# A change to a kernel

A Trainium2 kernel in raw Bass. Each change is traced through the code before it is run; then its result is given, and at the end why.

## The inputs

From the reference program:

~~~python
kernel_name = 'mk_perceiver_d2_seqx_r8_9d4441'
~~~

The reference program's inputs, by name, type and shape:

~~~text
x: float32 [128, 32, 128]
ctx_1024: float32 [128, 257, 128]
L0_xattn_Wk: float32 [128, 128]
L0_xattn_Wv: float32 [128, 128]
L0_xattn_bv: float32 [128]
L0_xattn_Wq: float32 [128, 128]
L0_xattn_bq: float32 [128]
L0_xattn_Wo: float32 [128, 128]
L0_xattn_bo: float32 [128]
L0_attn_Wq: float32 [128, 128]
L0_attn_bq: float32 [128]
L0_attn_Wk: float32 [128, 128]
L0_attn_bk: float32 [128]
L0_attn_Wv: float32 [128, 128]
L0_attn_bv: float32 [128]
L0_attn_Wpos: float32 [128, 128]
L0_attn_Wf: float32 [128, 128]
L0_attn_bf: float32 [128]
L0_attn_u: float32 [16, 8]
L0_attn_v: float32 [16, 8]
L0_attn_gamma: float32 [128]
L0_attn_beta: float32 [128]
L0_ffn_Wg: float32 [128, 8]
L0_ffn_alpha: float32 [8]
L0_ffn_ln_w: float32 [8, 128]
L0_ffn_ln_b: float32 [8, 128]
L0_ffn_fc1_w: float32 [8, 128, 512]
L0_ffn_fc1_b: float32 [8, 512]
L0_ffn_fc2_w: float32 [8, 512, 128]
L0_ffn_fc2_b: float32 [8, 128]
L1_xattn_Wq: float32 [128, 128]
L1_xattn_Wk: float32 [128, 128]
L1_xattn_Wv: float32 [128, 128]
L1_xattn_Wo: float32 [128, 128]
L1_xattn_bo: float32 [128]
L1_attn_w_q: float32 [128, 128]
L1_attn_w_k: float32 [128, 32]
L1_attn_w_v: float32 [128, 32]
L1_attn_w_o: float32 [128, 128]
L1_attn_norm_w: float32 [128]
L1_ffn_router_w: float32 [8, 128]
L1_ffn_w1: float32 [8, 128, 512]
L1_ffn_w2: float32 [8, 512, 128]
~~~

## The kernel

This version passes the check below. Parts that the changes do not touch are left out, as marked.

~~~python
from contextlib import ExitStack
import numpy as np
import concourse.bass as bass
from concourse import mybir
from concourse.alu_op_type import AluOpType as ALU
F32 = mybir.dt.float32
I32 = mybir.dt.int32
U32 = mybir.dt.uint32
ACT = mybir.ActivationFunctionType
AX = mybir.AxisListType
DS = bass.ds
P = 128
# ... lines 13 to 17 left out
HALF = TILES // 2
# ... lines 19 to 22 left out
E, F, FC = 8, 512, 4
# ... lines 24 to 77 left out
class Tile:
    def __init__(self, step, p, stage, halves=HALF, unroll=2):
        self.half, self.par, self.unroll = step + (p - stage) // unroll, (p - stage) % unroll, unroll
        self.two = self.par % 2
        self.known = isinstance(step, int)
        self.live = not self.known or 0 <= self.half < halves
# ... lines 84 to 86 left out
    def cols(self, width=P):
        return DS(self.n * width, width) if not self.known else slice(self.n * width, (self.n + 1) * width)
# ... lines 89 to 92 left out
    def past(self, back=1):
        return not self.known or self.n >= back
    def unit(self, u, back=0, each=16):
        return self.n * each + u + 1 - back
    def past_unit(self, u, back, each=16):
        return not self.known or self.n * each + u >= back
    def before(self, back=1, each=1):
        return (self.n + 1 - back) * each
def over_tiles(eng, stages, work, halves=HALF, unroll=2):
    if unroll > 2:
        halves = halves * 2 // unroll
    lag = -(-stages // unroll)
    first = lag + 1
    for step in range(first):
        for p in range(unroll):
            work(lambda s, a=step, b=p: Tile(a, b, s, halves, unroll))
    with eng.Fori(first, halves) as step:
        for p in range(unroll):
            work(lambda s, a=step, b=p: Tile(a, b, s, halves, unroll))
    for step in range(halves, halves + lag):
        for p in range(unroll):
            work(lambda s, a=step, b=p: Tile(a, b, s, halves, unroll))
class Tail:
# ... lines 116 to 146 left out
    def pool_all(self, pool):
# ... lines 148 to 153 left out
        for out, a, b in self.forms:
            for dst, x, y, op in ((f, mv[:, :, 1], a, ALU.mult), (f, f, b, ALU.add), (out[:, :], f, C_POW, ALU.pow)):
                if step:
                    pool.wait_ge(self.pool_step, step)
                nc.gpsimd.tensor_tensor(dst, x, const(y), op).then_inc(self.pool_step, 1)
                step += 1
        nc.gpsimd.tensor_tensor(m.MEAN[:, :], mv[:, :, 0], const(C_ONES), ALU.mult).then_inc(self.pool_step, 1)
    def pool(self, pool, t):
# ... lines 162 to 167 left out
        for out, a, b in self.forms:
            r = self.rstd[:, 0:1]
            for n, (dst, x, y, op) in enumerate(((r, mv[:, 1:2], a, ALU.mult), (r, r, b, ALU.add),
                                                 (out[:, t.cols(1)], r, C_POW, ALU.pow))):
                nc.gpsimd.tensor_tensor(dst, x, m.const[:, y:y + 1], op).then_inc(self.pool_step, 1)
# ... lines 173 to 183 left out
def setup_pass(m):
# ... lines 185 to 196 left out
    with nc.Block() as block:
        @block.sync
        def _(sp):
# ... lines 200 to 202 left out
            for dst, src in loads:
                sp.dma_start(dst, src).then_inc(loaded, 16)
# ... lines 205 to 208 left out
        def _(pe):
# ... lines 210 to 216 left out
            for n, (vec, wt, row) in enumerate(bias):
                dst = m.ps[2 + n][:, 0:D]
                if vec:
                    k = m.colidx[vec]
                    mm(dst, m.cols[:, k:k + 1].broadcast_to([D, P]), ws[wt][:, :], start=True, stop=False)
                mm(dst, ones_row, m.rows[0:1, row * D:(row + 1) * D], start=not vec, stop=True).then_inc(folded, 1)
# ... lines 223 to 225 left out
        def _(dve):
# ... lines 227 to 235 left out
            for n, dst in enumerate((m.b0, m.bA, m.bX)):
                nc.vector.tensor_copy(dst[:, :], m.ps[2 + n][:, 0:D]).then_inc(evac, 1)
# ... lines 238 to 248 left out
def cross_one_head(m):
# ... lines 250 to 260 left out
    with ExitStack() as own, nc.Block() as block:
# ... lines 262 to 271 left out
        def bank_read(pe, a, b, read_a, read_b):
            if a.known and not a.live:
# ... lines 274 to 279 left out
        def _(sp):
# ... lines 281 to 287 left out
            over_tiles(sp, 2, work)
        @block.tensor
        def _(pe):
# ... lines 291 to 354 left out
            over_tiles(pe, STAGES, work)
        @block.scalar
        def _(act):
# ... lines 358 to 407 left out
            over_tiles(act, STAGES, work)
        @block.vector
        def _(dve):
# ... lines 411 to 421 left out
                    nc.vector.tensor_reduce(nmax[:, t.par:t.par + 1], ps[3 + t.par][:, 0:CTX], AX.X, ALU.max,
                                            negate=True).then_inc(s["maxed"], 1)
                t = at(3)
                if t.live:
                    dve.wait_ge(s["pT_ps"], t.nth())
                    if t.past(2):
                        dve.wait_ge(s["o_ps"], t.before(2))
                    nc.vector.tensor_copy(pT[:85, t.par, 2, :], ps[5][:85, 2 * P:3 * P])
                    nc.vector.tensor_copy(pT[:KC, t.par, 0:2, :], ps[5][:KC, 0:2 * P]).then_inc(s["pT"], 1)
                    if t.past(2):
                        dve.wait_ge(s["o"], t.before(2))
                    nc.vector.reciprocal(recip[:, t.par:t.par + 1], total[:, t.par:t.par + 1]).then_inc(s["recip"], 1)
                t = at(6)
                if t.live:
                    dve.wait_ge(s["y_ps"], t.nth())
                    dve.wait_ge(s["xb"], t.nth())
                    nc.vector.tensor_tensor(m.X[:, t.cols()], ps[7][:, 0:D], xb[:, t.par, :],
                                            ALU.add).then_inc(tail.x_new, 1)
                    tail.dve(dve, t)
                t = at(7)
                if t.live:
                    dve.wait_ge(tail.pool_step, t.nth(tail.steps))
                    if t.past(2):
                        dve.wait_ge(s["z2T_ps"], t.before(2))
                    normed(m, z2[:, t.par, :], t, m.RN).then_inc(s["z2"], 1)
            over_tiles(dve, STAGES, work)
        @block.gpsimd
        def _(pool):
            def work(at):
                t = at(4)
                if t.live:
                    if t.past(2):
                        pool.wait_ge(tail.x_new, t.before(2))
                    nc.gpsimd.tensor_tensor(xb[:, t.par, :], m.X[:, t.cols()], m.b0[:, :], ALU.add).then_inc(s["xb"], 1)
                t = at(6)
                if t.live:
                    tail.pool(pool, t)
                t = at(2)
                if t.live:
                    if t.past(2):
                        pool.wait_ge(s["o_ps"], t.before(2))
                    pool.dma_start(ctxN[:, t.par], m.ctxN_dram[DS(t.n, 1)].rearrange(
                        "a p (b c d) -> p (a b) c d", b=B4, c=3)).then_inc(rows_in[t.par], 16)
            over_tiles(pool, STAGES, work)
def relative_scores(m):
    nc, ps = m.nc, m.ps
    done, moved, stored = m.sem("p3_done"), m.sem("p3_moved"), [m.sem(f"p3_stored{n}") for n in range(4)]
    moved_a = m.sem("p3_moved_a")
    with ExitStack() as own, nc.Block() as block:
        rows = own.enter_context(nc.sbuf_tensor("p3_rows", [P, 4, H * LEN], F32))
        @block.tensor
        def _(pe):
            for i in range(LEN):
                if i >= 8:
                    pe.wait_ge(moved_a if i % 2 else moved, (i - 8) // 2 + 1)
                bank = ps[i % 8][:, :].rearrange("p (h j) -> p h j", j=LEN)
                last = nc.tensor.matmul(bank[:, :, 0:i + 1], m.QV[:, i::LEN], m.ptab[:, :, LEN - i:LEN + 1],
                                        start=True, stop=(i == LEN - 1))
                if i < LEN - 1:
                    last = nc.tensor.matmul(bank[:, :, i + 1:LEN], m.QV[:, i + 1::LEN], m.ptab[:, :, 0:LEN - 1 - i],
                                            start=False, stop=True)
                last.then_inc(done, 1)
        @block.vector
        def _(dve):
            for i in range(0, LEN, 2):
                dve.wait_ge(done, i + 1)
                if i >= 4:
                    dve.wait_ge(stored[i % 4], 16 * (i // 4))
                nc.vector.tensor_copy(rows[:, i % 4, :], ps[i % 8][:, :]).then_inc(moved, 1)
        @block.scalar
        def _(act):
            for i in range(1, LEN, 2):
                act.wait_ge(done, i + 1)
                if i >= 4:
                    act.wait_ge(stored[i % 4], 16 * (i // 4))
                nc.scalar.activation(rows[:, i % 4, :], ps[i % 8][:, :], ACT.Copy).then_inc(moved_a, 1)
        @block.sync
        def _(sp):
            for i in range(LEN):
                sp.wait_ge(moved_a if i % 2 else moved, i // 2 + 1)
# ... lines 502 to 507 stand in the diff
        "z", "zT_ps", "zT", "qk_ps", "v_ps", "q", "k", "v", "k_dve", "k_pool", "scores", "summed", "maxed",
        "shifted", "probs", "pT_ps", "pT", "o_ps", "recip", "o", "oT_ps", "oT", "y_ps", "xb", "zres", "ones",
        "experts_in", "b1_ps", "scaled")}
    bd_in = [m.sem(name + "_bd_in_a"), m.sem(name + "_bd_in_b")]
    tail = Tail(m, name, [sinks(m, "z")] + ([sinks(m, "ln")] if relative else []))
    ident = c[:, C_ID:C_ID + P]
    col = lambda n: m.cols[:, m.colidx[n]:m.colidx[n] + 1]
    scale = float(D if relative else HD) ** -0.5
    STAGES = 5
    BY_DVE = 3 if relative else 2
    BY_POOL = B4 - BY_DVE
    with ExitStack() as own, nc.Block() as block:
        sb = lambda n, shape: own.enter_context(nc.sbuf_tensor(name + "_" + n, shape, F32))
        z, qT, kT = (sb(n, [P, 2, P]) for n in ("z", "qT", "kT"))
        zT4 = sb("zT4", [P, 2, B4, H4, LEN])
        k_all = sb("k_all", [P, 2, B4, H, LEN])
        v_all = sb("v_all", [P, 2, B4 * G, H4, HD + 1])
        bd = sb("bd", [P, 2, H * LEN])
        score, prob = sb("score", [P, 2, H * LEN]), sb("prob", [P, 2, H * LEN])
        mx, recip = sb("mx", [P, 2, H]), sb("recip", [P, 2, H])
        pT = sb("pT", [P, 2, G, P])
        o, oT, xb, zres = (sb(n, [P, 2, P]) for n in ("o", "oT", "xb", "zres"))
        wq = m.w["Wq_a" if relative else "w_q"][:, :]
        if relative:
            wk, wv = m.w["Wk_a"][:, :], m.w["Wv_a"][:, :]
        else:
            wk, wv = m.w["w_k"][:, :], m.w["w_v"][:, :]
        wo = m.w["Wf" if relative else "w_o"][:, :]
        rope = c[:, C_ROPE:C_ROPE + LEN].unsqueeze(1).broadcast_to([P, B4, LEN])
        by_seq = lambda ap: ap.rearrange("p (b i) -> p b i", i=LEN)
        by_head = lambda ap: ap.rearrange("p (h j) -> p h j", j=LEN)
        @block.sync
        def _(sp):
            def work(at):
                t = at(2)
                if t.live:
                    if t.past(2):
# ... lines 545 to 557 stand in the diff
                t = at(3)
                if t.live:
                    pe.wait_ge(s["q"], t.nth())
                    pe.wait_ge(s["k_dve"], t.nth(BY_DVE))
                    pe.wait_ge(s["k_pool"], t.nth(BY_POOL))
                    if t.past(2):
                        pe.wait_ge(s["summed"], t.before(2))
                    for b in range(B4):
                        last = nc.tensor.matmul(ps[3 + t.par][b * LEN:(b + 1) * LEN, :],
                                                qT[:, t.par, b * LEN:(b + 1) * LEN], k_all[:, t.par, b],
                                                start=True, stop=True, tile_position=(0, b * LEN))
                    last.then_inc(s["scores"], 1)
                t = at(1)
                if t.live:
                    pe.wait_ge(s["zT"], t.nth())
                    if t.past():
                        pe.wait_ge(s["q"], t.before())
                        pe.wait_ge(s["k"], t.before())
                    nc.tensor.matmul(ps[1][:, 0:P], wq, zT4[:, t.par, :, 0, :], start=True, stop=True)
                    nc.tensor.matmul(ps[1][:, P:2 * P], wk, zT4[:, t.par, :, 0, :], start=True, stop=True).then_inc(s["qk_ps"], 1)
                t = at(4)
                if t.live:
                    pe.wait_ge(s["probs"], t.nth())
                    if t.past():
                        pe.wait_ge(s["pT"], t.before())
                    for g in range(G):
                        last = nc.tensor.transpose(ps[5][:, g * P:(g + 1) * P], prob[:, t.par, g * P:(g + 1) * P], ident)
                    last.then_inc(s["pT_ps"], 1)
                t = at(2)
                if t.live:
                    if t.past():
                        pe.wait_ge(s["v"], t.before(1, H4))
                    for b in range(B4):
                        last = nc.tensor.matmul(ps[2][:, b * D:(b + 1) * D], zT4[:, t.par, b], wv, start=True, stop=True)
                    last.then_inc(s["v_ps"], 1)
                t = at(5)
                if t.live:
                    pe.wait_ge(s["o"], t.nth())
                    if t.past():
                        pe.wait_ge(tail.x_new, t.before())
                    nc.tensor.transpose(ps[7][:, P:2 * P], o[:, t.par, :], ident).then_inc(s["oT_ps"], 1)
                t = at(4)
                if t.live:
                    pe.wait_ge(s["pT"], t.nth())
                    pe.wait_ge(s["v"], t.nth(H4))
                    if t.past():
                        pe.wait_ge(s["o"], t.before())
                    for b in range(B4):
                        for g in range(G):
                            w = H4 * (HD + 1)
                            last = nc.tensor.matmul(ps[6][b * LEN:(b + 1) * LEN, g * w:(g + 1) * w],
                                                    pT[:, t.par, g, b * LEN:(b + 1) * LEN],
                                                    v_all[:, t.par, b * G + g], start=True, stop=True,
                                                    tile_position=(0, b * LEN))
                    last.then_inc(s["o_ps"], 1)
                t = at(5)
                if t.live:
                    pe.wait_ge(s["oT"], t.nth())
                    nc.tensor.matmul(ps[7][:, 0:D], oT[:, t.par, :], wo, start=True, stop=True).then_inc(s["y_ps"], 1)
                t = at(0)
                if t.live:
                    pe.wait_ge(s["z"], t.nth())
                    if t.past():
                        pe.wait_ge(s["zT"], t.before())
# ... lines 622 to 628 stand in the diff
                            last = nc.tensor.matmul(ps[0][:, k:k + 1], m.w1[:, k * P:(k + 1) * P], m.ln_b[:, e:e + 1],
                                                    start=True, stop=True)
                        last.then_inc(s["b1_ps"], 1)
            over_tiles(pe, STAGES, work)
        @block.scalar
        def _(act):
            def work(at):
                t = at(1)
                if t.live and relative:
                    act.wait_ge(s["qk_ps"], t.nth())
                    if t.past(2):
                        act.wait_ge(s["scores"], t.before(2))
                    nc.scalar.activation(qT[:, t.par, :], ps[1][:, 0:P], ACT.Identity,
                                         bias=m.bqu[:, 0:1]).then_inc(s["q"], 1)
                    if t.past(2):
                        act.wait_ge(s["k_dve"], t.before(2, BY_DVE))
                        act.wait_ge(s["k_pool"], t.before(2, BY_POOL))
                    nc.scalar.activation(kT[:, t.par, :], ps[1][:, P:2 * P], ACT.Identity,
                                         bias=col("bk_a")).then_inc(s["k"], 1)
                t = at(4)
                if t.live:
                    act.wait_ge(s["pT_ps"], t.nth())
                    if t.past(2):
                        act.wait_ge(s["o_ps"], t.before(2))
                    nc.scalar.activation(pT[:, t.par], ps[5][:, :].rearrange("p (g n) -> p g n", g=G),
                                         ACT.Copy).then_inc(s["pT"], 1)
                t = at(5)
                if t.live:
                    act.wait_ge(s["oT_ps"], t.nth())
                    if t.past(2):
                        act.wait_ge(s["y_ps"], t.before(2))
                    nc.scalar.activation(oT[:, t.par, :], ps[7][:, P:2 * P], ACT.Copy).then_inc(s["oT"], 1)
                t = at(2)
                if t.live:
                    act.wait_ge(s["v_ps"], t.nth())
                    act.wait_ge(s["ones"], 3)
                    if t.past(2):
                        act.wait_ge(s["o_ps"], t.before(2))
                    for h in range(H4):
                        rows = slice(h * LEN, (h + 1) * LEN)
                        nc.scalar.activation(v_all[rows, t.par, :, h, 0:HD],
                                             ps[2][rows, :].rearrange("p (n h d) -> p n h d", h=H4, d=HD)[:, :, h, :],
                                             ACT.Copy).then_inc(s["v"], 1)
                t = at(0)
                if t.live:
                    act.wait_ge(s["zT_ps"], t.nth())
                    if t.past(2):
                        act.wait_ge(s["v_ps"], t.before(2))
                    four = by_seq(ps[0][:, 0:P]).unsqueeze(2).broadcast_to([P, B4, H4, LEN])
                    if relative:
                        nc.scalar.activation(zT4[:, t.par], four, ACT.Identity, scale=col("gamma"),
                                             bias=col("beta")).then_inc(s["zT"], 1)
                    else:
                        nc.scalar.activation(zT4[:, t.par], four, ACT.Copy,
                                             scale=col("norm_w")).then_inc(s["zT"], 1)
                t = at(3)
                if t.live:
                    act.wait_ge(s["shifted"], t.nth())
                    if t.past(2):
                        act.wait_ge(s["pT_ps"], t.before(2))
                    nc.scalar.activation(prob[:, t.par, :], score[:, t.par, :], ACT.Exp, scale=scale).then_inc(s["probs"], 1)
                t = at(1)
                if relative and t.known and t.n in range(TILES, TILES + E // 2):
                    for e in range(2 * (t.n - TILES), 2 * (t.n - TILES) + 2):
                        act.wait_ge(s["b1_ps"], e + 1)
                        w = m.w1[:, e * F:(e + 1) * F]
                        nc.scalar.activation(w, w, ACT.Copy, scale=m.ln_w[:, e:e + 1]).then_inc(s["scaled"], 1)
            over_tiles(act, STAGES, work)
        @block.vector
        def _(dve):
            def spread(t, b):
                return nc.vector.tensor_tensor(
                    k_all[:, t.par, b], kT[:, t.par, b * LEN:(b + 1) * LEN].unsqueeze(1).broadcast_to([P, H, LEN]),
                    c[:, C_M16:C_M16 + H].unsqueeze(2).broadcast_to([P, H, LEN]), ALU.mult)
            nc.vector.memset(v_all[:, :, :, :, :], 0.0).then_inc(s["ones"], 1)
            dve.wait_ge(s["ones"], 1)
            for par in range(2):
                nc.vector.tensor_copy(v_all[:, par, :, :, HD], c[:, C_M4P:C_M4P + H4].unsqueeze(1).broadcast_to(
                    [P, B4 * G, H4])).then_inc(s["ones"], 1)
            def work(at):
# ... lines 709 to 770 left out
            over_tiles(dve, STAGES, work)
            if relative:
                dve.wait_ge(s["b1_ps"], E)
                nc.vector.tensor_tensor(m.bias[:, :].rearrange("p (e f) -> p e f", e=E)[:, :, D:D + FC],
                                        ps[0][:, 0:E * FC].rearrange("p (e f) -> p e f", f=FC),
                                        m.b1[:, :].rearrange("p (e f) -> p e f", f=FC), ALU.add).then_inc(s["scaled"], 1)
        @block.gpsimd
        def _(pool):
# ... lines 779 to 782 left out
                    if t.past(2):
                        pool.wait_ge(s["scores"], t.before(2))
                    for b in range(BY_DVE, B4):
                        nc.gpsimd.tensor_tensor(
                            k_all[:, t.par, b],
                            kT[:, t.par, b * LEN:(b + 1) * LEN].unsqueeze(1).broadcast_to([P, H, LEN]),
                            c[:, C_M16:C_M16 + H].unsqueeze(2).broadcast_to([P, H, LEN]), ALU.mult).then_inc(s["k_pool"], 1)
                t = at(3)
                if t.live:
                    pool.wait_ge(s["maxed"], t.nth())
                    sc = by_head(score[:, t.par, :])
                    nc.gpsimd.tensor_tensor(sc, sc, mx[:, t.par, :].unsqueeze(2).broadcast_to([P, H, LEN]),
                                            ALU.subtract).then_inc(s["shifted"], 1)
                t = at(6)
                if t.live:
                    tail.pool(pool, t)
                t = at(4)
                if t.live:
                    if t.past(2):
                        pool.wait_ge(tail.x_new, t.before(2))
                    if relative:
                        more = m.bA[:, :]
                    else:
                        pool.wait_ge(s["zres"], t.nth())
                        more = zres[:, t.par, :]
                    nc.gpsimd.tensor_tensor(xb[:, t.par, :], m.X[:, t.cols()], more, ALU.add).then_inc(s["xb"], 1)
            over_tiles(pool, STAGES + 1, work)
def relative_attention(m):
    self_attention(m, "p4", True)
def causal_attention(m):
    self_attention(m, "p8", False)
def cross_many_heads(m):
    nc, ps, c = m.nc, m.ps, m.const
    LAST = 2 * P
    s = {n: m.sem("p6_" + n) for n in (
        "z", "zT_ps", "zT", "q_ps", "q", "k_ps", "k", "v_ps", "v", "scores", "last", "maxed", "shifted", "mT_ps", "mT",
        "p_last", "sT", "probs", "sums_ps", "masked", "halves", "recip", "oT", "y_ps", "xb", "zeroed")}
    ctx_in = [m.sem("p6_ctx_in_a"), m.sem("p6_ctx_in_b")]
    vl_in = [m.sem("p6_vl_in_a"), m.sem("p6_vl_in_b")]
    experts_in = m.sem("p6_experts_in")
    y_in, added = [m.sem("p6_y_in_a"), m.sem("p6_y_in_b")], m.sem("p6_added")
    tail = Tail(m, "p6", [sinks(m, "z"), sinks(m, "rms")])
    ident = c[:, C_ID:C_ID + P]
    ones, second = c[:, C_ONES:C_ONES + P], c[:, C_SECOND:C_SECOND + P]
    s0 = float(D) ** -0.5
    quad = m.quad[:, :].rearrange("p (g n) -> p g n", g=G)
    with ExitStack() as own, nc.Block() as block:
        sb = lambda n, shape: own.enter_context(nc.sbuf_tensor("p6_" + n, shape, F32))
        ctxT = sb("ctxT", [P, 2, B4, CTX])
        z, zT, oT, xb = (sb(n, [P, 2, P]) for n in ("z", "zT", "oT", "xb"))
        q_all = sb("q_all", [P, 2, B4, H4, LEN])
        kT, v, vl = sb("kT", [P, B4, CTX]), sb("v", [P, B4, 2, P]), sb("vl", [P, 2, B4, LEN])
        nm, nmT, p_last = sb("nm", [P, 2, P]), sb("nmT", [P, 2, P]), sb("p_last", [P, B4, P])
        pT = sb("pT", [P, 2, G, 2 * P])
        masked = sb("masked", [P, 2, H4, LEN])
        halves, recip = sb("halves", [P, 2, LEN]), sb("recip", [P, LEN])
        y = sb("y", [P, 2, TOPK * D])
        joined = Tail(m, "p6_joined", [sinks(m, "z")], (sb("bnst", [P, 2, 6]), sb("mv", [P, 2, 2]), sb("rstd", [P, 4])))
        gates = m.gates[:, :, :].rearrange("p t k -> p (t k)")
        results = m.ys_dram[0:TOPK * TOKENS, :].rearrange("(n k) d -> n (k d)", k=TOPK)
        last_values = m.vl_dram.rearrange("(t b) (g e) -> g t b e", b=B4, g=G)
        def seq(t, b, back=0):
            return t.unit(b, back, B4)
        def past(t, b, back):
            return t.past_unit(b, back, B4)
        @block.sync
        def _(sp):
            def work(at):
                t = at(0)
                if t.live:
                    if t.past(2):
                        sp.wait_ge(joined.x_new, t.before(2))
                    sp.dma_start(y[:, t.par, :], results[t.cols(), :]).then_inc(y_in[t.par], 16)
                t = at(2)
                if t.live:
                    if t.past(2):
                        sp.wait_ge(s["v_ps"], t.before(2, B4))
                    sp.dma_start(ctxT[:, t.par], m.ctxT_dram[:, t.cols(B4 * CTX)].rearrange(
                        "d (b k) -> d b k", k=CTX)).then_inc(ctx_in[t.par], 16)
                    if t.past(2):
# ... lines 863 to 872 stand in the diff
            def scores(t, b):
                pe.wait_ge(s["q"], t.nth())
                pe.wait_ge(s["k"], seq(t, b))
                if past(t, b, 2):
                    pe.wait_ge(s["probs"], seq(t, b, 2))
                for g in range(G):
                    rows = slice(32 * g, 32 * g + 32)
                    last = mm(quad[:, g, 0:CTX], q_all[rows, t.par, b], kT[rows, b, :],
                              start=True, stop=True, tile_position=(32 * g, 0))
                last.then_inc(s["scores"], 1)
            def scores_turned(t, b, following):
                pe.wait_ge(s["mT"], seq(t, b))
                if following.live:
                    pe.wait_ge(s["maxed"], seq(t, b, -1))
                else:
                    pe.wait_ge(s["probs"], seq(t, b, 1))
                for n in range(2):
                    for g in range(G):
                        rows = slice(32 * g, 32 * g + 32)
                        mm(quad[:, g, n * P:(n + 1) * P], kT[rows, b, n * P:(n + 1) * P], q_all[rows, t.par, b],
                           start=True, stop=False, tile_position=(32 * g, 0))
                    for g in range(G):
                        two = slice(32 * g, 32 * g + 2)
                        last = mm(quad[:, g, n * P:(n + 1) * P], second[two, :], nmT[two, b % 2, :],
                                  start=False, stop=True, tile_position=(32 * g, 0))
                last.then_inc(s["sT"], 1)
            def keys(t, b):
                pe.wait_ge(ctx_in[t.par], t.nth_of_pair(16))
                if past(t, b, 1):
                    pe.wait_ge(s["k"], seq(t, b, 1))
                mm(ps[4][:, 0:CTX], m.w["WkT_x"][:, :], ctxT[:, t.par, b, :], start=True, stop=True).then_inc(s["k_ps"], 1)
            def values(t, b):
                if past(t, b, 1):
                    pe.wait_ge(s["v"], seq(t, b, 1))
                for n in range(2):
                    last = mm(ps[5][:, n * P:(n + 1) * P], ctxT[:, t.par, b, n * P:(n + 1) * P],
                              m.w["WvT_x"][:, :], start=True, stop=True)
                last.then_inc(s["v_ps"], 1)
            def weigh(t, b):
                pe.wait_ge(s["probs"], seq(t, b))
                pe.wait_ge(s["v"], seq(t, b))
                pe.wait_ge(s["p_last"], seq(t, b))
                pe.wait_ge(vl_in[t.par], t.nth_of_pair(16))
                if past(t, b, 1):
                    pe.wait_ge(s["masked"], seq(t, b, 1))
                for n in range(2):
                    for g in range(G):
                        rows = slice(32 * g, 32 * g + 32)
                        mm(ps[6][rows, 0:P], v[:, b, n, rows], pT[:, b % 2, g, n * P:(n + 1) * P],
                           start=(n == 0), stop=False, tile_position=(0, 32 * g), skip_group_check=True)
                for g in range(G):
                    rows, one = slice(32 * g, 32 * g + 32), slice(32 * g, 32 * g + 1)
                    mm(ps[6][rows, 0:P], vl[one, t.par, b, :], p_last[one, b, :],
                       start=False, stop=True, tile_position=(32 * g, 32 * g), skip_group_check=True)
                for n in range(2):
                    for g in range(G):
                        rows = slice(32 * g, 32 * g + 32)
                        mm(ps[6][rows, P:2 * P], ones[:, 0:32], pT[:, b % 2, g, n * P:(n + 1) * P],
                           start=(n == 0), stop=False, tile_position=(0, 32 * g), skip_group_check=True)
                for g in range(G):
                    rows, one = slice(32 * g, 32 * g + 32), slice(32 * g, 32 * g + 1)
                    last = mm(ps[6][rows, P:2 * P], ones[one, 0:32], p_last[one, b, :],
                              start=False, stop=True, tile_position=(32 * g, 32 * g), skip_group_check=True)
                last.then_inc(s["sums_ps"], 1)
            def turn_max(t, u, b, cur, nxt, prev):
                pe.wait_ge(s["shifted"], seq(t, u))
                if b == 1 and nxt.live:
                    pe.wait_ge(s["zT"], nxt.nth())
                elif b == 2 and nxt.live:
                    pe.wait_ge(s["q"], nxt.nth())
                elif b == 3 and prev.live:
                    pe.wait_ge(tail.x_new, prev.nth())
                elif past(t, u, 1):
                    pe.wait_ge(s["mT"], seq(t, u, 1))
                nc.tensor.transpose(ps[7][:, 0:P], nm[:, u % 2, :], ident).then_inc(s["mT_ps"], 1)
            def steps(at):
                cur, nxt, prev = at(3), at(2), at(4)
                for b in range(B4):
                    if cur.live:
                        scores_turned(cur, b, cur if b + 1 < B4 else nxt)
# ... lines 953 to 981 left out
            over_tiles(pe, 4, steps)
        @block.scalar
        def _(act):
# ... lines 985 to 1015 left out
            over_tiles(act, 4, steps)
        def gate(t, k):
            n = t.n * TOPK + k
            return gates[:, n:n + 1] if t.known else gates[:, DS(n, 1)]
        @block.vector
        def _(dve):
# ... lines 1022 to 1052 left out
            def steps(at):
                cur, nxt, prev = at(3), at(2), at(4)
                for b in range(B4):
# ... lines 1056 to 1060 left out
                    done, u0 = (cur, b - 1) if b else (prev, B4 - 1)
                    if done.live:
                        mask(done, u0)
# ... lines 1064 to 1073 left out
                    if done.live:
                        finish(done, u0)
# ... lines 1076 to 1106 left out
            over_tiles(dve, 4, steps)
        @block.gpsimd
        def _(pool):
# ... lines 1110 to 1120 left out
            over_tiles(pool, 4, steps)
def lay_out_experts(f):
    def first(w):
        return w.transpose(1, 0, 2).reshape(D, E * F)
    def second(w):
        return w.reshape(E, FC, P, D).transpose(2, 0, 1, 3).reshape(P, E * FC * D)
    return {
        "Wg": f["L0_ffn_Wg"], "router_T": f["L1_ffn_router_w"].T,
        "w1_0": first(f["L0_ffn_fc1_w"]), "w2_0": second(f["L0_ffn_fc2_w"]),
        "w1_1": first(f["L1_ffn_w1"]), "w2_1": second(f["L1_ffn_w2"]),
        "ln_wT": f["L0_ffn_ln_w"].T, "ln_bT": f["L0_ffn_ln_b"].T,
        "b1_T": f["L0_ffn_fc1_b"].reshape(E, FC, P).transpose(2, 0, 1).reshape(P, E * FC),
        "b2": np.tile(f["L0_ffn_fc2_b"].reshape(1, E * D), (P, 1)), "alpha": np.tile(f["L0_ffn_alpha"][None], (P, 1)),
    }
def route(m, name, layer):
# ... lines 1136 to 1145 left out
    scaled = layer == 0
    LOADS = 2 if scaled else 1
    with ExitStack() as own, nc.Block() as block:
# ... lines 1149 to 1162 left out
        full, before = sb("full", [P, E, TILES]), sb("before", [P, E, E])
# ... lines 1164 to 1181 left out
        def _(pe):
# ... lines 1183 to 1207 left out
            over_tiles(pe, STAGES, work, unroll=SETS)
# ... lines 1209 to 1213 left out
        def _(act):
# ... lines 1215 to 1235 left out
            over_tiles(act, STAGES, work, unroll=SETS)
# ... lines 1237 to 1239 left out
        def _(dve):
# ... lines 1241 to 1305 left out
            over_tiles(dve, STAGES, work, unroll=SETS)
# ... lines 1307 to 1319 left out
            stages = [
# ... lines 1321 to 1337 left out
                lambda: ts(m.job_expert[:, AROUND:AROUND + JOBS], job[:, :], float(F), None, ALU.mult),
# ... lines 1339 to 1358 left out
        def _(pool):
# ... lines 1360 to 1373 left out
            over_tiles(pool, STAGES, work, unroll=SETS)
            for sem in scattered:
                pool.wait_ge(sem, TILES // SETS * 16 * TOPK)
def experts(m, name, layer):
# ... lines 1378 to 1384 left out
    gelu = ACT.Gelu_apprx_tanh if layer == 0 else ACT.Gelu
    ident = m.const[:, C_ID:C_ID + P]
    biased = layer == 0
    with ExitStack() as own, nc.Block() as block:
# ... lines 1389 to 1392 left out
        w, h, aT = (sb(n, [P, 2, F]) for n in ("w", "h", "aT"))
        def experts_of(engine, half, first):
# ... lines 1395 to 1397 left out
            return nc.values_load_multi_w_load_instructions(
                ap, engines=[engine], min_val=0, max_val=(E - 1) * F, skip_runtime_bounds_check_because=
                "route() sums one expert's first column, or none, into each entry")[1]
        @block.sync
        def _(sp):
# ... lines 1403 to 1410 left out
            over_tiles(sp, STAGES, work, HALVES, SETS)
        @block.gpsimd
        def _(pool):
# ... lines 1414 to 1424 left out
            over_tiles(pool, STAGES, work, HALVES, SETS)
# ... lines 1426 to 1428 left out
        def _(pe):
            held = []
            def work(at):
# ... lines 1432 to 1435 left out
                if t.live:
# ... lines 1437 to 1439 left out
                    for f in range(FC):
                        last = nc.tensor.matmul(ps[6 + t.two][:, 0:D], aT[:, t.two, f * P:(f + 1) * P],
                                                m.w2[:, DS(held[p] + f * D, D)], start=(f == 0), stop=(f == FC - 1))
# ... lines 1443 to 1459 left out
            over_tiles(pe, STAGES, work, HALVES, SETS)
        @block.scalar
        def _(act):
# ... lines 1463 to 1480 left out
            over_tiles(act, STAGES, work, HALVES, SETS)
        @block.vector
        def _(dve):
            held = []
            def work(at):
# ... lines 1486 to 1500 left out
                if t.live:
                    if t.past(2):
                        dve.wait_ge(s["h_ps"], t.before(2))
                    nc.vector.tensor_scalar(w[:, t.two, :], m.w1[:, DS(held[p + SECOND - FIRST], F)], 1.0, None,
# ... lines 1505 to 1514 left out
            over_tiles(dve, STAGES, work, HALVES, SETS)
def combine(m, name):
# ... lines 1517 to 1521 left out
    with ExitStack() as own, nc.Block() as block:
# ... lines 1523 to 1527 left out
        def _(sp):
            for n in range(TILES // GROUP):
                tiles = slice(n * GROUP, (n + 1) * GROUP)
# ... lines 1531 to 1561 left out
def build(nc, a, out, upto=99):
    m = Chip()
    m.nc = nc
    with ExitStack() as ctx:
# ... lines 1566 to 1589 left out
        m.b1, m.ln_w, m.ln_b = sb("b1", [P, E * FC]), sb("ln_w", [P, E]), sb("ln_b", [P, E])
        m.job_row, m.job_expert = sb("job_row", [P, JOBS], I32), sb("job_expert", [P, AROUND + JOBS + AROUND], I32)
        m.w1, m.w2 = sb("w1", [P, E * F]), sb("w2", [P, E * F])
        m.bias = sb("bias", [P, E * F])
# ... lines 1594 to 1653 left out
~~~

## The check

Each version is built for the chip and then run in the instruction-level simulator with its race detector on. The run must end, and the outputs must be finite and agree with the reference within bounds. A version can fail by a data race, a semaphore race, a deadlock, NaN or inf, wrong values, a read of memory that it has not written, or a refusal by the build. The simulator fills memory that was never written with NaN and refuses most reads of bytes that still belong to an earlier tile.

## Change 1, to the kernel above

~~~diff
--- before.py
+++ after.py
@@ -502,6 +502,10 @@
                 sp.dma_start(m.bd_dram[:, i, :], rows[:, i % 4, :]).then_inc(stored[i % 4], 16)
             for n in range(4):
                 sp.wait_ge(stored[n], 16 * (LEN // 4))
+def load_expert(m, eng, layer, e, done):
+    part = slice(e * F, (e + 1) * F)
+    eng.dma_start(m.w1[:, part], m.a[f"w1_{layer}"][:, part]).then_inc(done, 16)
+    eng.dma_start(m.w2[:, part], m.a[f"w2_{layer}"][:, part]).then_inc(done, 16)
 def self_attention(m, name, relative):
     nc, ps, c = m.nc, m.ps, m.const
     s = {n: m.sem(name + "_" + n) for n in (
@@ -545,13 +549,15 @@
                         sp.wait_ge(s["summed"], t.before(2))
                     sp.dma_start(bd[:, t.par, :], m.bd_dram.rearrange("s i n -> (s i) n")[t.cols(), :]
                                  ).then_inc(bd_in[t.par], 16)
+                    if t.known and 1 <= t.n <= E:
+                        load_expert(m, sp, 0, t.n - 1, s["experts_in"])
             if relative:
-                for dst, src in ((m.w1, "w1_0"), (m.w2, "w2_0"), (m.ln_w, "ln_wT"), (m.ln_b, "ln_bT"), (m.b1, "b1_T")):
+                over_tiles(sp, E + 2, work)
+                for dst, src in ((m.ln_w, "ln_wT"), (m.ln_b, "ln_bT"), (m.b1, "b1_T")):
                     sp.dma_start(dst[:, :], m.a[src]).then_inc(s["experts_in"], 16)
                 sp.dma_start(m.bias[:, :].rearrange("p (e f) -> p e f", e=E)[:, :, 0:D],
                              m.a["b2"].rearrange("p (e d) -> p e d", e=E)).then_inc(s["experts_in"], 16)
-                over_tiles(sp, 2, work)
-                sp.wait_ge(s["experts_in"], 16 * 6)
+                sp.wait_ge(s["experts_in"], 16 * (2 * E + 4))
         @block.tensor
         def _(pe):
             def work(at):
@@ -622,7 +628,7 @@
                     nc.tensor.transpose(ps[0][:, 0:P], z[:, t.par, :], ident).then_inc(s["zT_ps"], 1)
                 t = at(0)
                 if relative and t.known and t.n in range(TILES, TILES + E // 2):
-                    pe.wait_ge(s["experts_in"], 16 * 6)
+                    pe.wait_ge(s["experts_in"], 16 * (2 * E + 4))
                     pe.wait_ge(s["zT"], TILES)
                     for e in range(2 * (t.n - TILES), 2 * (t.n - TILES) + 2):
                         for k in range(e * FC, (e + 1) * FC):
@@ -863,10 +869,10 @@
                         sp.wait_ge(s["sums_ps"], t.before(2, B4))
                     sp.dma_start(vl[0:P:LEN, t.par], last_values[:, DS(t.n, 1)].rearrange(
                         "g a b e -> g (a b) e")).then_inc(vl_in[t.par], 16)
-            sp.dma_start(m.w1[:, :], m.a["w1_1"]).then_inc(experts_in, 16)
-            sp.dma_start(m.w2[:, :], m.a["w2_1"]).then_inc(experts_in, 16)
-            over_tiles(sp, 2, work)
-            sp.wait_ge(experts_in, 32)
+                    if t.known and 1 <= t.n <= E:
+                        load_expert(m, sp, 1, t.n - 1, experts_in)
+            over_tiles(sp, E + 2, work)
+            sp.wait_ge(experts_in, 16 * 2 * E)
         @block.tensor
         def _(pe):
             mm = nc.tensor.matmul
~~~

### Trace

1. Hunks in order.
- New helper `load_expert`: two DMAs per expert, into columns `e*F:(e+1)*F` of `m.w1` and `m.w2`, 16 each on `done`.
- `self_attention`, SP: expert loads after the `bd` load when `1 <= t.n <= E`; `over_tiles(sp, 2, work)` becomes `over_tiles(sp, E + 2, work)` and moves ahead of the loads of `m.ln_w`, `m.ln_b`, `m.b1`, `m.bias`; the final wait becomes `16 * (2 * E + 4)`.
- PE in the same function: its `experts_in` wait takes the same total.
- `cross_many_heads`, SP: two whole loads are replaced by per-expert loads after `vl`; loop `E + 2`; final wait `16 * 2 * E`.

2. Sizes. `relative_scores` moves 128 rows per `i` into `bd_dram[:, i, :]`, one per sequence. Four sequences fill 128 partitions, so LEN = 32, there are 128*32 = 4096 tokens, TILES = 32 and HALF = 16. E = 8, F = 512, FC = 4.

3. Do the tile numbers survive the new stage count? Stages 10, unroll 2: `lag` = 5, `first` = 6. `at(2)` gives half = step-1, so n = 2*step-2+p. Steps 0 to 5 give -2,-1 (dead), then 0,1 | 2,3 | 4,5 | 6,7 | 8,9. `Fori(6, 16)` gives halves 5 to 14, n = 10 to 29. Step 16 gives 30, 31; steps 17 to 20 have half 16 or more, dead. Each tile appears once, in order. In p6, `at(0)` has half = step: 0 to 15 live, 16 to 20 dead. The sequence is the same as with two stages.

4. Is every expert loaded exactly once? n = 1 loads expert 0 at step 1, n = 4 loads expert 3, n = 8 loads expert 7 at step 5. All are Python-known, because `first` = 6 keeps them ahead of the Fori. In the loop `t.known` is False and the comparison is short-circuited. In the epilogue n = 30, 31 lie outside 1..8. That is 8 calls and 16 DMAs.

5. Slices. `first(w)` lays w1 out as `[D, E*F]`, expert e at e*512. `second(w)` gives columns `(E, FC, D)`, and FC*D = 4*128 = 512 = F, so expert e is again at e*512. Source and destination are both [128, 512] fp32. `e = 7` ends at 4096, the width of `m.w1` and `m.w2`. `m.a` was already indexed by these names.

6. Semaphore totals. p4: 16 expert DMAs plus ln_w, ln_b, b1, b2 make 20, so 320 = 16*(16+4). p6: 16 DMAs, 256 = 16*2*8. Many DMAs in flight share one semaphore; the Trainium skill's DMA page warns that a partial count does not identify which transfer landed. Both p4 waits ask for the full total, after which nothing is outstanding. The p6 wait printed does too. Any other use of p6 `experts_in` in omitted lines is not visible.

7. Does moving `ln_b`, `b1` and the rest last leave a reader early? PE reads `m.w1` and `m.ln_b` only after 320. ACT reads `m.ln_w` and rewrites `m.w1` after `b1_ps >= e + 1`, which PE increments after that wait. DVE reads `m.b1` and writes columns `D:D + FC` of `m.bias` after `b1_ps >= E`; the DMA wrote columns `0:D`, and it also finished before PE passed. These readers are closed by the same chain.

8. Are the destinations still in use when the loads arrive? They previously began at the block's entry and now begin later in the same block, so any earlier phase's reader is further behind. No printed instruction in p6 reads `m.w1` or `m.w2`. Within p4, the only readers are the b1 matmuls and the scaling.

9. New dependency: PE's 320 now waits for SP to finish the whole tile loop. Can this cycle? SP's last `bd` load, n = 31, waits `summed >= t.before(2)` = 30, meaning tiles 0 to 29 summed. PE reaches its 320 wait first with `at(0).n = 32`, step 16, p = 0. In that trip `at(s).n` = 32-s.

10. PE's order within the trip: scores of 29, projection of 31, transposes of 28, values of 30, then tile 27's oT, tile 28's o, tile 27's y; the b1 block is last. Scores of 29 need `summed >= 28`, tiles 0 to 27, and `q`, `k_dve`, `k_pool` of 29, all from earlier trips. So scores 29 are issued before PE blocks, and `bd` of 29 needed only summed 28.

11. Can DVE reach sum 29? Its body is omitted. The printed consumers place it: Pool waits `maxed` and ACT waits `shifted` at stage 3, then ACT makes `probs` for stage 4 on PE. A stage 3 sum on DVE runs in trip 32, where everything PE owes that trip is already issued ahead of the b1 block. ACT's first `b1_ps` wait comes with `at(1).n = 32`, trip 33, at the end of its body, so all of ACT's trip 32 work is free. Pool has no wait on experts. Sum 29 arrives, SP issues `bd` 31, then four loads, and 320 is reached without PE.

12. Could SP itself stall earlier on something held by the expert loads? Inside `work` it waits only on `summed`; the DMAs are issued without a wait between them. In p6 its waits are `joined.x_new`, `v_ps`, `sums_ps`, none printed as depending on `experts_in`. PE, ACT and DVE there keep their loops, and each engine has its own Fori, so the changed split on SP alone needs no match.

13. Does the causal call, with `relative` False, reach `load_expert`? `over_tiles(sp, E + 2, work)` stays under `if relative:`, so p8 issues none and does not overwrite `w1` or `w2`.

14. `bd` and `vl` buffers: the added DMAs sit after the `.then_inc` of the tile load and touch neither buffer nor `bd_in`/`vl_in`. HWDGE completion is not FIFO, but no wait infers one load from another's semaphore.

15. Descriptor load per added DMA: 128 partitions of 2 KiB rows, 16 engines, far under the 65,535 limit. No SBUF, PSUM or semaphore is added.

16. Weighing: coverage, slices, totals and readers all close. The riskiest new access is PE's read of `m.w1` and `m.ln_b` behind a wait that depends on SP finishing its tiles; `pe.wait_ge(s["experts_in"], 16 * (2 * E + 4))` orders the data, and PE having issued scores 29 before it breaks the possible cycle. The residue is the omitted DVE order. The forecast is a pass.

Verdict before the run: it passes the check (chance of passing: 90 in 100).

### Result

The version passed the check. It also gave the right result on a Trainium2 chip.

## Why change 1 passed

A near version read memory that it had not written, or went out of bounds:

~~~text
RuntimeError: Attempt to read data for sbuf tensor sb_ln_b (id: 28) accessed memory that's uninitialized
~~~

From that version to this one:

~~~diff
--- before.py
+++ after.py
@@ -629,5 +629,5 @@
                 t = at(0)
                 if relative and t.known and t.n in range(TILES, TILES + E // 2):
-                    pe.wait_ge(s["experts_in"], 16 * 6)
+                    pe.wait_ge(s["experts_in"], 16 * (2 * E + 4))
                     pe.wait_ge(s["zT"], TILES)
                     for e in range(2 * (t.n - TILES), 2 * (t.n - TILES) + 2):
~~~

The easiest place to break is PE's wait before the `b1` matmuls. Those read `m.w1` and `m.ln_b`, and the SP queue now issues the `m.ln_b` load after its whole tile loop. One semaphore, `experts_in`, counts 16 expert DMAs and four small ones: 20 * 16 = 320, which is `16 * (2 * E + 4)`. Only that total says that everything landed. This follows from the code's counts, and the Trainium skill's DMA page warns that increments of DMAs in flight together on one semaphore cannot be told apart.

The near version kept `16 * 6` = 96 on PE. Six of the early expert DMAs are enough for 96. `s["zT"]` at `TILES` orders nothing about the `m.ln_b` load. PE therefore read `m.ln_b` before it was written, which is what the message names for `sb_ln_b`.

The full wait makes PE depend on SP finishing its loop. SP's last `bd` load needs `summed` at 30. PE issues the scores of tile 29 earlier in the same trip as its first `b1` block, so no cycle appears in the printed lines, and the run ended. `over_tiles(sp, E + 2, work)` keeps tiles 1 to 8 Python-known (steps 0 to 5), so all eight experts are loaded.

The trace in hindsight. The forecast was right. Steps 6 and 7 decided it: 20 DMAs make 320, and PE, ACT and DVE readers all sit behind PE's full wait. Steps 9 to 11 closed the new dependency on SP's loop. Step 11 rested on the omitted DVE body; the pass settles that the sum of tile 29 arrives. Step 6 left open other uses of `experts_in` in omitted p6 lines; the pass showed no fault there. The trace did not work out what the old 96 would have let through, though step 6 gave the reason that a partial count is unsafe.

To carry over. When a load is split or moved behind others on a shared DMA semaphore, recount every wait on it, since an old smaller total can be met by different transfers; then check that the engine waiting for the new total has already issued what the loading queue needs.
